# A change to a kernel

A Trainium2 kernel in raw Bass. Each change is traced through the code before it is run; then its result is given, and at the end why.

## The inputs

From the reference program:

~~~python
kernel_name = 'mk_seq_postln_d1_jaxref_r8_f21b35'
~~~

The reference program's inputs, by name, type and shape:

~~~text
L0_attn_x: float32 [8, 512, 128]
L0_attn_Wq: float32 [128, 128]
L0_attn_bq: float32 [128]
L0_attn_Wk: float32 [128, 128]
L0_attn_bk: float32 [128]
L0_attn_Wv: float32 [128, 128]
L0_attn_bv: float32 [128]
L0_attn_Wo: float32 [128, 128]
L0_attn_bo: float32 [128]
L0_ffn_wf: float32 [128, 128]
L0_ffn_uf: float32 [128, 128]
L0_ffn_bf: float32 [128]
L0_ffn_wi: float32 [128, 128]
L0_ffn_ui: float32 [128, 128]
L0_ffn_bi: float32 [128]
L0_ffn_wc: float32 [128, 128]
L0_ffn_uc: float32 [128, 128]
L0_ffn_bc: float32 [128]
L0_ffn_wo: float32 [128, 128]
L0_ffn_uo: float32 [128, 128]
L0_ffn_bo: float32 [128]
L0_ffn_in_c: float32 [128]
~~~

## The kernel

This version passes the check below.

~~~python
from contextlib import ExitStack
import concourse.bass as bass
from concourse import mybir
ALU = mybir.AluOpType
ACT = mybir.ActivationFunctionType
F32 = mybir.dt.float32
F32R = mybir.dt.float32r
T = 8
N = 512
D = 128
C = N // D
DZ = D + 1
H_TILES = 4
DVE_AHEAD, POOL_AHEAD, ACT_AHEAD = 2, 3, 5
WC = 2
DVE_NORM = [1,1,1,1,1,1,1,3]
LN_EPS = 1e-5
Z_EPS = 1e-6
WK_T, WQ_T = range(2)
WV, WO_T = range(2)
GATES = 3
BQ, BF, BI, BC, C0, BV = range(6)
COLS = 6
BK_ROW, BOUT_ROW = range(2)
HIGH, LOW, ONE = 0, 32, 64
WARM_UP = 8
def build(nc, x, xt, w_kq, w_vo_in, w_gate, w_out, rows, att_row, out):
    with ExitStack() as ctx:
        def sb(name, shape, dt=F32):
            return ctx.enter_context(nc.sbuf_tensor(name, shape, dt))
        def bank(name):
            return ctx.enter_context(nc.psum_tensor(name, [D, N], F32))
        def sem(name):
            return ctx.enter_context(nc.semaphore(name))
        x_rows = sb("x_rows", [D, T, C, D])
        x_cols = sb("x_cols", [D, T, C, D])
        wkq = sb("wkq", [D, 2 * D + COLS])
        wvo_in = sb("wvo_in", [D, 2, D])
        wgate = sb("wgate", [D, 2 * GATES, D])
        wout = sb("wout", [D, 2, D])
        col = wkq[:, 2 * D:]
        row = sb("row", [LOW + 1, 2, D])
        batt = sb("batt", [D, D])
        ident = sb("ident", [D, D])
        ones_r = sb("ones_r", [D, D], F32R)
        minus_half = sb("minus_half", [D, C])
        minus_one = sb("minus_one", [D, 1])
        half_b = sb("half_b", [D, 2])
        s0 = sb("s0", [D, 1])
        first_b = sb("first_b", [D, GATES])
        wgate_hi = sb("wgate_hi", [D, 2 * GATES, D], F32R)
        wgate_lo = sb("wgate_lo", [D, 2 * GATES, D], F32R)
        uo_half = sb("uo_half", [D, D])
        bv_wide = sb("bv_wide", [D, D])
        w_vo = sb("w_vo", [D, D])
        bias_z = sb("bias_z", [D, DZ])
        eps_z = sb("eps_z", [D, DZ])
        row_hi = sb("row_hi", [LOW + 1, 2, D], F32R)
        row_parts = sb("row_parts", [D, 2, D], F32R)
        table = sb("table", [D, 1])
        k_exp = sb("k_exp", [D, 2, C, D])
        k_rows = sb("k_rows", [D, 2, C, D])
        q_exp = sb("q_exp", [D, 2, N])
        q_relu = sb("q_relu", [D, 2, N])
        q_cols = sb("q_cols", [D, 2, C, D])
        k_pair = sb("k_pair", [D, 2, D])
        k_sum = sb("k_sum", [D, 2, D])
        xk = sb("xk", [D, 2, D])
        kvo = sb("kvo", [D, 2, DZ])
        z_inv = sb("z_inv", [D, 2, C])
        x1 = sb("x1", [D, T, C, D])
        stats = sb("stats", [D, 2 * T, C, 6])
        mean_var = sb("mean_var", [D, 2 * T, C, 2])
        var_eps = sb("var_eps", [D, 2 * T, C])
        rstd = sb("rstd", [D, 2 * T, C])
        shift = sb("shift", [D, T, C])
        x1_cols = sb("x1_cols", [D, T, C, D])
        x1_hi = sb("x1_hi", [D, 2, N], F32R)
        x1_lo = sb("x1_lo", [D, 2, N], F32R)
        th_f = sb("th_f", [D, N])
        th_i = sb("th_i", [D, N])
        th_c = sb("th_c", [D, N])
        keep = sb("keep", [D, N])
        new = sb("new", [D, N])
        s = sb("s", [D, 2, C, D])
        s_hi = sb("s_hi", [D, 2, N], F32R)
        s_lo = sb("s_lo", [D, 2, N], F32R)
        h_rows = sb("h_rows", [D, H_TILES, C, D])
        ps_k, ps_q = bank("ps_k"), bank("ps_q")
        ps_f, ps_i, ps_c = bank("ps_f"), bank("ps_i"), bank("ps_c")
        ps_x1 = bank("ps_x1")
        ps_ctx = ctx.enter_context(nc.psum_tensor("ps_ctx", [D, 2, N], F32))
        ctx_view = ps_ctx[:, :, 0:2 * DZ].rearrange("p b (c d) -> p b c d", d=DZ)
        small = ps_ctx[:, 1, 2 * DZ:3 * DZ]
        out_banks = [ps_k[:], ps_q[:], ps_ctx[:, 0, :], ps_ctx[:, 1, :], ps_x1[:], ps_f[:], ps_i[:], ps_c[:]]
        kq_in, vo_in, gate_in, out_in = sem("kq_in"), sem("vo_in"), sem("gate_in"), sem("out_in")
        row_in, batt_in = sem("row_in"), sem("batt_in")
        x_rows_in = [sem(f"x_rows_in{t}") for t in range(T)]
        x_cols_in = [sem(f"x_cols_in{t}") for t in range(T)]
        ident_ok, ones_ok, minus_one_ok, pool_c = sem("ident_ok"), sem("ones_ok"), sem("minus_one_ok"), sem("pool_c")
        vecs_ok, rows_ok, eps_z_ok, dve_c = sem("vecs_ok"), sem("rows_ok"), sem("eps_z_ok"), sem("dve_c")
        split_hi, split_lo = sem("split_hi"), sem("split_lo")
        setup_mm, bias_z_ok, w_vo_ok, first_b_ok = sem("setup_mm"), sem("bias_z_ok"), sem("w_vo_ok"), sem("first_b_ok")
        k_mm, k_exp_ok, k_ok = sem("k_mm"), sem("k_exp_ok"), sem("k_ok")
        q_mm, q_exp_ok, q_relu_ok, q_ok = sem("q_mm"), sem("q_exp_ok"), sem("q_relu_ok"), sem("q_ok")
        k_pair_ok, k_sum_ok, xk_mm, xk_ok = sem("k_pair_ok"), sem("k_sum_ok"), sem("xk_mm"), sem("xk_ok")
        kvo_mm, kvo_ok = sem("kvo_mm"), sem("kvo_ok")
        ctx_mm, z_ok, y_ok = sem("ctx_mm"), sem("z_ok"), sem("y_ok")
        y_small_ok = sem("y_small_ok")
        st_ok, agg_ok, var_ok, rstd_ok, x1_ok = sem("st_ok"), sem("agg_ok"), sem("var_ok"), sem("rstd_ok"), sem("x1_ok")
        shift_ok = sem("shift_ok")
        x1t_mm, x1c_ok, x1hi_ok, x1lo_ok = sem("x1t_mm"), sem("x1c_ok"), sem("x1hi_ok"), sem("x1lo_ok")
        f_mm, i_mm, c_mm = sem("f_mm"), sem("i_mm"), sem("c_mm")
        f_ok, i_ok, c_ok = sem("f_ok"), sem("i_ok"), sem("c_ok")
        keep_ok, new_ok, s_ok, shi_ok, slo_ok = sem("keep_ok"), sem("new_ok"), sem("s_ok"), sem("shi_ok"), sem("slo_ok")
        out_mm, h_ok, w_ok, y2_ok, stored = sem("out_mm"), sem("h_ok"), sem("w_ok"), sem("y2_ok"), sem("stored")
        y2_act_ok, wp_ok = sem("y2_act_ok"), sem("wp_ok")
        block = ctx.enter_context(nc.Block())
        def rows_of(dram, t):
            return dram[t].rearrange("(p c) d -> p c d", c=C)
        def periods():
            def inside(v):
                return v if 0 <= v < T else None
            for n in range(T + 2):
                yield inside(n + 1), inside(n), inside(n - 1), inside(n - 2)
        @block.sync
        def _(sp):
            sp.dma_start(x_cols[:, 0], xt[0]).then_inc(x_cols_in[0], 16)
            sp.dma_start(row[:], rows.partition_broadcast(LOW + 1)).then_inc(row_in, 16)
            sp.dma_start(wvo_in[:], w_vo_in).then_inc(vo_in, 16)
            sp.dma_start(x_rows[:, 0], rows_of(x, 0)).then_inc(x_rows_in[0], 16)
            sp.dma_start(batt[:], att_row.partition_broadcast(D)).then_inc(batt_in, 16)
            sp.dma_start(wgate[:], w_gate).then_inc(gate_in, 16)
            for t in range(1, T):
                sp.dma_start(x_cols[:, t], xt[t]).then_inc(x_cols_in[t], 16)
                sp.dma_start(x_rows[:, t], rows_of(x, t)).then_inc(x_rows_in[t], 16)
                if t == 1:
                    sp.dma_start(wout[:], w_out).then_inc(out_in, 16)
            for t in range(T):
                sp.wait_ge(y2_ok, sum(DVE_NORM[:t + 1]))
                sp.wait_ge(y2_act_ok, t + 1)
                sp.dma_start(rows_of(out, t), x1[:, t]).then_inc(stored, 16)
            sp.wait_ge(stored, 16 * T)
        @block.gpsimd
        def _(pool):
            nc.gpsimd.memset(minus_one[:], -1.0).then_inc(minus_one_ok, 1)
            nc.gpsimd.memset(ident[:], 0.0).then_inc(pool_c, 1)
            nc.gpsimd.memset(minus_half[:], -0.5).then_inc(pool_c, 1)
            pool.wait_ge(pool_c, 2)
            nc.gpsimd.affine_select(out=ident[:], in_=ident[:], compare_op=ALU.not_equal, fill=1.0, base=0,
                                    pattern=[[-1, D]], channel_multiplier=1).then_inc(ident_ok, 1)
            def key_sums(a):
                pool.wait_ge(k_ok, a + 1)
                if a >= 1:
                    pool.wait_ge(k_sum_ok, a)
                nc.gpsimd.tensor_tensor(k_pair[:], k_rows[:, a % 2, 0:2], k_rows[:, a % 2, 2:4], ALU.add).then_inc(k_pair_ok, 1)
                pool.wait_ge(k_pair_ok, a + 1)
                if a >= 2:
                    pool.wait_ge(kvo_mm, a - 1)
                nc.gpsimd.tensor_tensor(k_sum[:, a % 2], k_pair[:, 0], k_pair[:, 1], ALU.add).then_inc(k_sum_ok, 1)
            def reciprocal_root(n):
                pool.wait_ge(var_ok, n + 1)
                nc.gpsimd.tensor_tensor(rstd[:, n], var_eps[:, n], minus_half[:], ALU.pow).then_inc(rstd_ok, 1)
            def second_residual(t):
                pool.wait_ge(h_ok, t + 1)
                nc.gpsimd.tensor_tensor(x1[:, t, WC:], x1[:, t, WC:], h_rows[:, t % H_TILES, WC:], ALU.add).then_inc(wp_ok, 1)
            key_sums(0)
            for k, a, b, t in periods():
                if t is not None and t >= 1:
                    pool.wait_ge(shi_ok, t)
                    nc.gpsimd.tensor_tensor(s_lo[:, (t - 1) % 2], s[:, (t - 1) % 2].rearrange("p c d -> p (c d)"),
                                            s_hi[:, (t - 1) % 2].bitcast(F32), ALU.subtract).then_inc(slo_ok, 1)
                if b is not None:
                    reciprocal_root(b)
                if k is not None:
                    key_sums(k)
            for t in range(POOL_AHEAD):
                second_residual(t)
            for t in range(T):
                reciprocal_root(T + t)
                if t + POOL_AHEAD < T:
                    second_residual(t + POOL_AHEAD)
        @block.tensor
        def _(pe):
            def warm_up():
                pe.wait_ge(ones_ok, 1)
                for _ in range(WARM_UP):
                    nc.tensor.matmul(ps_f[:], ones_r[:], ones_r[:].unsqueeze(1).to_broadcast([D, C, D]),
                                     start=True, stop=True)
            def keys(a):
                if a == 0:
                    pe.wait_ge(kq_in, 16)
                pe.wait_ge(x_cols_in[a], 16)
                if a >= 1:
                    pe.wait_ge(k_exp_ok, a)
                    pe.wait_ge(k_ok, a)
                for c in range(C):
                    nc.tensor.matmul(ps_k[:, c * D:(c + 1) * D], x_cols[:, a, c], wkq[:, WK_T * D:(WK_T + 1) * D],
                                     start=(c == 0), stop=False, skip_group_check=True)
                if a == 0:
                    pe.wait_ge(rows_ok, 1)
                nc.tensor.matmul(ps_k[:], ones_r[:], row_parts[:, BK_ROW].unsqueeze(1).to_broadcast([D, C, D]),
                                 start=False, stop=True, skip_group_check=True).then_inc(k_mm, 1)
            def queries(a):
                if a >= 1:
                    pe.wait_ge(q_relu_ok, a)
                nc.tensor.matmul(ps_q[:], wkq[:, WQ_T * D:(WQ_T + 1) * D], x_cols[:, a].rearrange("p c d -> p (c d)"),
                                 start=True, stop=True).then_inc(q_mm, 1)
            def keys_x(a):
                pe.wait_ge(x_rows_in[a], 16)
                pe.wait_ge(k_ok, a + 1)
                if a >= 1:
                    pe.wait_ge(y_small_ok, a)
                for c in range(C):
                    mm = nc.tensor.matmul(small[:, 0:D], x_rows[:, a, c], k_rows[:, a % 2, c],
                                          start=(c == 0), stop=(c == C - 1))
                mm.then_inc(xk_mm, 1)
            def key_values(a):
                if a == 0:
                    pe.wait_ge(bias_z_ok, 1)
                    pe.wait_ge(w_vo_ok, 1)
                pe.wait_ge(k_sum_ok, a + 1)
                pe.wait_ge(xk_ok, a + 1)
                nc.tensor.matmul(small[:], k_sum[:, a % 2], bias_z[:], start=True, stop=False, skip_group_check=True)
                nc.tensor.matmul(small[:, 0:D], xk[:, a % 2], w_vo[:], start=False, stop=True,
                                 skip_group_check=True).then_inc(kvo_mm, 1)
            def context(b):
                pe.wait_ge(q_ok, b + 1)
                pe.wait_ge(kvo_ok, b + 1)
                if b >= 1:
                    pe.wait_ge(y_ok, b)
                for c in range(C):
                    mm = nc.tensor.matmul(ctx_view[:, c // 2, c % 2], q_cols[:, b % 2, c], kvo[:, b % 2],
                                          start=True, stop=True, skip_group_check=True)
                mm.then_inc(ctx_mm, 1)
            def x1_turned(b):
                if b == 0:
                    pe.wait_ge(ident_ok, 1)
                pe.wait_ge(x1_ok, b + 1)
                if b >= 1:
                    pe.wait_ge(x1c_ok, b)
                for c in range(C):
                    mm = nc.tensor.transpose(ps_x1[:, c * D:(c + 1) * D], x1[:, b, c], ident[:])
                mm.then_inc(x1t_mm, 1)
            gates = [(ps_f, f_ok, f_mm), (ps_i, i_ok, i_mm), (ps_c, c_ok, c_mm)]
            def gate_x_high(g, t):
                ps, used, _ = gates[g]
                if t == 0:
                    pe.wait_ge(split_lo, 1)
                if t >= 1:
                    pe.wait_ge(used, t)
                pe.wait_ge(x1hi_ok, t + 1)
                nc.tensor.matmul(ps[:], wgate_hi[:, g], x1_hi[:, t % 2], start=True, stop=False)
                nc.tensor.matmul(ps[:], wgate_lo[:, g], x1_hi[:, t % 2], start=False, stop=False)
            def gate_x_low(g, t):
                ps, _, done = gates[g]
                pe.wait_ge(x1lo_ok, t + 1)
                mm = nc.tensor.matmul(ps[:], wgate_hi[:, g], x1_lo[:, t % 2], start=False, stop=(t == 0))
                if t == 0:
                    mm.then_inc(done, 1)
            def gate_s_high(g, t):
                ps, u, last = gates[g][0], GATES + g, (t - 1) % 2
                pe.wait_ge(shi_ok, t)
                nc.tensor.matmul(ps[:], wgate_hi[:, u], s_hi[:, last], start=False, stop=False)
                nc.tensor.matmul(ps[:], wgate_lo[:, u], s_hi[:, last], start=False, stop=False)
            def gate_s_low(g, t):
                ps, _, done = gates[g]
                pe.wait_ge(slo_ok, t)
                nc.tensor.matmul(ps[:], wgate_hi[:, GATES + g], s_lo[:, (t - 1) % 2], start=False, stop=True).then_inc(done, 1)
            def gate_s(g, t):
                if t >= 1:
                    gate_s_high(g, t)
                    gate_s_low(g, t)
            def out_x(t):
                ps = out_banks[t]
                if t == 0:
                    pe.wait_ge(out_in, 16)
                    pe.wait_ge(k_ok, T)
                if t < 3:
                    pe.wait_ge(x1c_ok, t + 1)
                if t == 1:
                    pe.wait_ge(q_relu_ok, T)
                if t == 2:
                    pe.wait_ge(y_ok, T)
                    pe.wait_ge(y_small_ok, T)
                if t == 4:
                    pe.wait_ge(x1c_ok, T)
                if t >= T - GATES:
                    pe.wait_ge([f_ok, i_ok, c_ok][t - (T - GATES)], T)
                for c in range(C):
                    nc.tensor.matmul(ps[:, c * D:(c + 1) * D], x1_cols[:, t, c], wout[:, 0],
                                     start=(c == 0), stop=False, skip_group_check=True)
                nc.tensor.matmul(ps, ones_r[:], row_parts[:, BOUT_ROW].unsqueeze(1).to_broadcast([D, C, D]),
                                 start=False, stop=False, skip_group_check=True)
            def out_s(t):
                if t == 0:
                    pe.wait_ge(s_ok, T)
                for c in range(C):
                    mm = nc.tensor.matmul(out_banks[t][:, c * D:(c + 1) * D], s[:, (T - 1) % 2, c], uo_half[:],
                                          start=False, stop=(c == C - 1), skip_group_check=True)
                mm.then_inc(out_mm, 1)
            def setup_attention():
                pe.wait_ge(vo_in, 16)
                nc.tensor.matmul(ps_i[:, 0:D], wvo_in[:, WV], wvo_in[:, WO_T], start=True, stop=True,
                                 skip_group_check=True).then_inc(setup_mm, 1)
                pe.wait_ge(vecs_ok, 1)
                nc.tensor.matmul(ps_x1[:, 0:D], bv_wide[:], wvo_in[:, WO_T], start=True, stop=True,
                                 skip_group_check=True).then_inc(setup_mm, 1)
            def setup_gates():
                pe.wait_ge(gate_in, 16)
                for g in range(GATES):
                    mm = nc.tensor.matmul(ps_c[:, g:g + 1], wgate[:, GATES + g], col[:, C0:C0 + 1],
                                          start=True, stop=True, skip_group_check=True)
                mm.then_inc(setup_mm, 1)
            warm_up()
            keys(0)
            queries(0)
            setup_attention()
            for k, a, b, t in periods():
                if a == 0:
                    keys_x(a)
                    keys(k)
                    key_values(a)
                    context(a)
                    queries(k)
                    continue
                if k is not None:
                    keys(k)
                    if a == 1:
                        keys_x(a)
                    queries(k)
                if a == T - 1:
                    out_x(0)
                if t == T - 2:
                    out_x(1)
                if t == T - 1:
                    out_x(3)
                    for g in range(GATES):
                        gate_x_high(g, t)
                        gate_s_high(g, t)
                        gate_x_low(g, t)
                        if g == 0:
                            continue
                        if g == 1:
                            gate_s_low(0, t)
                        gate_s_low(g, t)
                    continue
                if t is not None:
                    for g in range(GATES):
                        gate_x_high(g, t)
                        gate_x_low(g, t)
                if a is not None and a > 1:
                    keys_x(a)
                if t == T - 2:
                    gate_s_high(0, t)
                    gate_s_high(1, t)
                    gate_s_low(0, t)
                    gate_s_low(1, t)
                elif t is not None:
                    gate_s(0, t)
                if a is not None:
                    key_values(a)
                    if a == 1:
                        setup_gates()
                if t is not None:
                    if t < T - 2:
                        gate_s(1, t)
                    gate_s(2, t)
                if a is not None:
                    context(a)
                if t == T - 2:
                    out_x(2)
                if b is not None:
                    x1_turned(b)
            out_x(4)
            for t in range(T):
                if t >= 5:
                    out_x(t)
                out_s(t)
        @block.scalar
        def _(act):
            act.dma_start(wkq[:], w_kq).then_inc(kq_in, 16)
            act.wait_ge(minus_one_ok, 1)
            nc.scalar.activation(table[:], minus_one[:], ACT.Exp)
            def key_exp(a):
                act.wait_ge(k_mm, a + 1)
                nc.scalar.activation(k_exp[:, a % 2].rearrange("p c d -> p (c d)"), ps_k[:], ACT.Exp,
                                     bias=minus_one[:, 0:1]).then_inc(k_exp_ok, 1)
            def query_exp(a):
                act.wait_ge(q_mm, a + 1)
                nc.scalar.activation(q_exp[:, a % 2], ps_q[:], ACT.Exp, bias=col[:, BQ:BQ + 1]).then_inc(q_exp_ok, 1)
                nc.scalar.activation(q_relu[:, a % 2], ps_q[:], ACT.Relu, bias=col[:, BQ:BQ + 1]).then_inc(q_relu_ok, 1)
            def tanh(ps, done, t, made, out_tile, scale, bias, ok):
                act.wait_ge(done, t + 1)
                if t >= 1:
                    act.wait_ge(made, t)
                nc.scalar.activation(out_tile[:], ps[:], ACT.Tanh, bias=bias, scale=scale).then_inc(ok, 1)
            def normalise(t):
                act.wait_ge(shift_ok, t + 1)
                for c in range(DVE_NORM[t], C):
                    ins = nc.scalar.activation(x1[:, t, c], x1[:, t, c], ACT.Identity, bias=shift[:, t, c:c + 1],
                                               scale=rstd[:, T + t, c:c + 1])
                ins.then_inc(y2_act_ok, 1)
            def xk_copy(a):
                act.wait_ge(xk_mm, a + 1)
                nc.scalar.activation(xk[:, a % 2], small[:, 0:D], ACT.Copy).then_inc(xk_ok, 1)
            def x1_high(b):
                act.wait_ge(x1t_mm, b + 1)
                nc.scalar.activation(x1_hi[:, b % 2], ps_x1[:], ACT.Copy).then_inc(x1hi_ok, 1)
            def x1_whole(b):
                act.wait_ge(x1lo_ok, b + 1)
                nc.scalar.activation(x1_cols[:, b].rearrange("p c d -> p (c d)"), ps_x1[:],
                                     ACT.Copy).then_inc(x1c_ok, 1)
            act.wait_ge(kq_in, 16)
            key_exp(0)
            query_exp(0)
            act.wait_ge(setup_mm, 1)
            nc.scalar.activation(w_vo[:], ps_i[:, 0:D], ACT.Copy).then_inc(w_vo_ok, 1)
            for k, a, b, t in periods():
                if a == 0:
                    xk_copy(a)
                if k is not None:
                    key_exp(k)
                if a == 1:
                    xk_copy(a)
                if t is not None and t >= 1:
                    act.wait_ge(s_ok, t)
                    nc.scalar.activation(s_hi[:, (t - 1) % 2], s[:, (t - 1) % 2].rearrange("p c d -> p (c d)"),
                                         ACT.Copy).then_inc(shi_ok, 1)
                if t is not None:
                    x1_whole(t)
                if k is not None:
                    query_exp(k)
                if a == 0:
                    act.wait_ge(gate_in, 16)
                    nc.scalar.activation(wgate_hi[:, 0:GATES], wgate[:, 0:GATES], ACT.Copy)
                    nc.scalar.activation(wgate_hi[:, GATES:2 * GATES], wgate[:, GATES:2 * GATES], ACT.Copy,
                                         scale=0.5).then_inc(split_hi, 1)
                if a is not None and a > 1:
                    xk_copy(a)
                if t is not None:
                    tanh(ps_f, f_mm, t, keep_ok, th_f, 0.5, half_b[:, 0:1] if t else first_b[:, 0:1], f_ok)
                    tanh(ps_i, i_mm, t, new_ok, th_i, 0.5, half_b[:, 1:2] if t else first_b[:, 1:2], i_ok)
                    tanh(ps_c, c_mm, t, new_ok, th_c, 1.0, col[:, BC:BC + 1] if t else first_b[:, 2:3], c_ok)
                if b is not None:
                    x1_high(b)
            for t in range(T + ACT_AHEAD):
                if t < T:
                    act.wait_ge(out_mm, t + 1)
                    if t >= H_TILES:
                        act.wait_ge(w_ok, t - H_TILES + 1)
                        act.wait_ge(wp_ok, t - H_TILES + 1)
                    nc.scalar.activation(h_rows[:, t % H_TILES].rearrange("p c d -> p (c d)"), out_banks[t],
                                         ACT.Tanh).then_inc(h_ok, 1)
                if t >= ACT_AHEAD:
                    normalise(t - ACT_AHEAD)
        @block.vector
        def _(dve):
            def setup():
                nc.vector.memset(ones_r[:].bitcast(F32), 1.0).then_inc(ones_ok, 1)
                nc.vector.memset(row_parts[:].bitcast(F32), 0.0).then_inc(dve_c, 1)
                nc.vector.memset(bias_z[:], 1.0).then_inc(dve_c, 1)
                nc.vector.memset(eps_z[:], Z_EPS).then_inc(dve_c, 1)
                dve.wait_ge(dve_c, 3)
                nc.vector.memset(row_parts[ONE:ONE + 1, BK_ROW].bitcast(F32), 1.0).then_inc(dve_c, 1)
                dve.wait_ge(dve_c, 4)
                dve.wait_ge(row_in, 16)
                nc.vector.tensor_copy(row_hi[LOW:LOW + 1], row[LOW:LOW + 1]).then_inc(dve_c, 1)
                nc.vector.tensor_copy(row_parts[HIGH:HIGH + 1], row[HIGH:HIGH + 1]).then_inc(dve_c, 1)
                dve.wait_ge(dve_c, 6)
                nc.vector.tensor_tensor(row_parts[LOW:LOW + 1], row[LOW:LOW + 1], row_hi[LOW:LOW + 1].bitcast(F32),
                                        ALU.subtract).then_inc(rows_ok, 1)
                dve.wait_ge(kq_in, 16)
                dve.wait_ge(ones_ok, 1)
                nc.vector.tensor_scalar(bv_wide[:], ones_r[:].bitcast(F32), col[:, BV:BV + 1], None,
                                        ALU.mult).then_inc(vecs_ok, 1)
                nc.vector.tensor_scalar(half_b[:], col[:, BF:BI + 1], 0.5, None, ALU.mult).then_inc(dve_c, 1)
                nc.vector.tensor_scalar(s0[:], col[:, C0:C0 + 1], 2.0, None, ALU.mult).then_inc(dve_c, 1)
                dve.wait_ge(batt_in, 16)
                nc.vector.tensor_scalar(eps_z[:, 0:D], batt[:], Z_EPS, None, ALU.mult).then_inc(eps_z_ok, 1)
            def setup_products():
                dve.wait_ge(setup_mm, 2)
                nc.vector.tensor_tensor(bias_z[:, 0:D], ps_x1[:, 0:D], batt[:], ALU.add).then_inc(bias_z_ok, 1)
            def first_biases():
                dve.wait_ge(setup_mm, 3)
                nc.vector.tensor_tensor(first_b[:], ps_c[:, 0:GATES], col[:, BF:BC + 1], ALU.add).then_inc(first_b_ok, 1)
                dve.wait_ge(first_b_ok, 1)
                nc.vector.tensor_scalar(first_b[:, 0:2], first_b[:, 0:2], 0.5, None, ALU.mult).then_inc(first_b_ok, 1)
            def split_low():
                dve.wait_ge(split_hi, 1)
                nc.vector.tensor_tensor(wgate_lo[:, 0:GATES], wgate[:, 0:GATES], wgate_hi[:, 0:GATES].bitcast(F32),
                                        ALU.subtract)
                g = slice(GATES, 2 * GATES)
                nc.vector.scalar_tensor_tensor(
                    wgate_lo[:, g].rearrange("p g d -> p (g d)"), wgate[:, g].rearrange("p g d -> p (g d)"), 0.5,
                    wgate_hi[:, g].rearrange("p g d -> p (g d)").bitcast(F32), ALU.mult, ALU.subtract).then_inc(split_lo, 1)
                dve.wait_ge(out_in, 16)
                nc.vector.tensor_scalar(uo_half[:], wout[:, 1], 0.5, None, ALU.mult).then_inc(dve_c, 1)
            def statistics(n, tile):
                for c in range(C):
                    st = nc.vector.bn_stats(stats[:, n, c], tile[:, c])
                st.then_inc(st_ok, 1)
            def moments(n):
                dve.wait_ge(st_ok, n + 1)
                for c in range(C):
                    ag = nc.vector.bn_aggr(mean_var[:, n, c], stats[:, n, c])
                ag.then_inc(agg_ok, 1)
            def variance(n):
                dve.wait_ge(agg_ok, n + 1)
                nc.vector.tensor_scalar(var_eps[:, n], mean_var[:, n, :, 1], LN_EPS, None, ALU.add).then_inc(var_ok, 1)
            def normalise(n, tile, done, chunks):
                dve.wait_ge(rstd_ok, n + 1)
                for c in range(chunks):
                    ins = nc.vector.tensor_scalar(tile[:, c], tile[:, c], mean_var[:, n, c, 0:1], rstd[:, n, c:c + 1],
                                                  ALU.subtract, ALU.mult)
                ins.then_inc(done, 1)
            def reciprocal_z(b):
                dve.wait_ge(ctx_mm, b + 1)
                nc.vector.reciprocal(z_inv[:, b % 2].rearrange("p (b c) -> p b c", c=2),
                                     ctx_view[:, :, :, D]).then_inc(z_ok, 1)
            def residual(b, chunks, done):
                dve.wait_ge(z_ok, b + 1)
                for c in chunks:
                    ins = nc.vector.scalar_tensor_tensor(x1[:, b, c], ctx_view[:, c // 2, c % 2, 0:D],
                                                         z_inv[:, b % 2, c:c + 1], x_rows[:, b, c, 0:D], ALU.mult, ALU.add)
                ins.then_inc(done, 1)
            def x1_low(b):
                dve.wait_ge(x1hi_ok, b + 1)
                nc.vector.tensor_tensor(x1_lo[:, b % 2], ps_x1[:], x1_hi[:, b % 2].bitcast(F32),
                                        ALU.subtract).then_inc(x1lo_ok, 1)
            def key_max(a):
                dve.wait_ge(k_exp_ok, a + 1)
                nc.vector.scalar_tensor_tensor(k_rows[:, a % 2], k_exp[:, a % 2], 1.0,
                                               ps_k[:].rearrange("p (c d) -> p c d", d=D), ALU.min,
                                               ALU.max).then_inc(k_ok, 1)
            def query_sum(a):
                dve.wait_ge(q_exp_ok, a + 1)
                dve.wait_ge(q_relu_ok, a + 1)
                nc.vector.scalar_tensor_tensor(q_cols[:, a % 2].rearrange("p c d -> p (c d)"), q_exp[:, a % 2], 1.0,
                                               q_relu[:, a % 2], ALU.min, ALU.add).then_inc(q_ok, 1)
            def key_values(a):
                if a == 0:
                    dve.wait_ge(eps_z_ok, 1)
                dve.wait_ge(kvo_mm, a + 1)
                nc.vector.tensor_tensor(kvo[:, a % 2], small[:], eps_z[:], ALU.add).then_inc(kvo_ok, 1)
            setup()
            key_max(0)
            setup_products()
            query_sum(0)
            for k, a, b, t in periods():
                if a == 0:
                    key_values(a)
                    key_max(k)
                    continue
                if b is not None:
                    reciprocal_z(b)
                    residual(b, range(C // 2, C), y_small_ok)
                    residual(b, range(C // 2), y_ok)
                    dve.wait_ge(y_ok, b + 1)
                    dve.wait_ge(y_small_ok, b + 1)
                    statistics(b, x1[:, b])
                    moments(b)
                    variance(b)
                if a == 1:
                    query_sum(a)
                if k is not None:
                    key_max(k)
                    if a > 1:
                        query_sum(k)
                if a is not None:
                    key_values(a)
                if b is not None:
                    normalise(b, x1[:, b], x1_ok, C)
                if a == 1:
                    split_low()
                    first_biases()
                    query_sum(k)
                if t is not None:
                    dve.wait_ge(f_ok, t + 1)
                    if t == 0:
                        nc.vector.tensor_scalar(keep[:], th_f[:], 1.0, s0[:, 0:1], ALU.add, ALU.mult).then_inc(keep_ok, 1)
                    else:
                        nc.vector.scalar_tensor_tensor(keep[:], th_f[:], 1.0, s[:, (t - 1) % 2].rearrange("p c d -> p (c d)"),
                                                       ALU.add, ALU.mult).then_inc(keep_ok, 1)
                    dve.wait_ge(i_ok, t + 1)
                    dve.wait_ge(c_ok, t + 1)
                    nc.vector.scalar_tensor_tensor(new[:], th_i[:], 1.0, th_c[:], ALU.add, ALU.mult).then_inc(new_ok, 1)
                    dve.wait_ge(keep_ok, t + 1)
                    dve.wait_ge(new_ok, t + 1)
                    nc.vector.scalar_tensor_tensor(s[:, t % 2].rearrange("p c d -> p (c d)"), keep[:], 0.5, new[:],
                                                   ALU.mult, ALU.add).then_inc(s_ok, 1)
                if b is not None:
                    x1_low(b)
            def second_residual(t):
                dve.wait_ge(h_ok, t + 1)
                nc.vector.tensor_tensor(x1[:, t, 0:WC], x1[:, t, 0:WC], h_rows[:, t % H_TILES, 0:WC], ALU.add).then_inc(w_ok, 1)
            def second_normalise(t):
                dve.wait_ge(rstd_ok, T + t + 1)
                nc.vector.scalar_tensor_tensor(shift[:, t], mean_var[:, T + t, :, 0], -1.0, rstd[:, T + t],
                                               ALU.mult, ALU.mult).then_inc(shift_ok, 1)
                for c in range(DVE_NORM[t]):
                    nc.vector.tensor_scalar(x1[:, t, c], x1[:, t, c], mean_var[:, T + t, c, 0:1], rstd[:, T + t, c:c + 1],
                                            ALU.subtract, ALU.mult).then_inc(y2_ok, 1)
            for t in range(DVE_AHEAD):
                second_residual(t)
            for t in range(T):
                dve.wait_ge(w_ok, t + 1)
                dve.wait_ge(wp_ok, t + 1)
                statistics(T + t, x1[:, t])
                if t + DVE_AHEAD < T:
                    second_residual(t + DVE_AHEAD)
                moments(T + t)
                if 1 <= t < T - 1:
                    second_normalise(t - 1)
                variance(T + t)
            second_normalise(T - 2)
            second_normalise(T - 1)
def kernel(**inputs):
    import numpy as np
    import concourse.bacc as bacc
    from concourse.bass_utils import run_bass_kernel_spmd
    i = {name.removeprefix("L0_"): np.asarray(a) for name, a in inputs.items()}
    x = np.ascontiguousarray(i["attn_x"])
    xt = np.ascontiguousarray(x.reshape(T, D, C, D).transpose(0, 3, 2, 1))
    def packed(*mats):
        return np.ascontiguousarray(np.stack(mats, axis=1))
    cols = packed(i["attn_bq"], i["ffn_bf"], i["ffn_bi"], i["ffn_bc"], i["ffn_in_c"], i["attn_bv"])
    arrays = {
        "x": x,
        "xt": xt,
        "w_kq": np.ascontiguousarray(np.concatenate([i["attn_Wk"].T, i["attn_Wq"].T, cols], axis=1)),
        "w_vo_in": packed(i["attn_Wv"], i["attn_Wo"].T),
        "w_gate": packed(*(i["ffn_" + n].T for n in ("wf", "wi", "wc", "uf", "ui", "uc"))),
        "w_out": packed(i["ffn_wo"].T, i["ffn_uo"].T),
        "rows": np.ascontiguousarray(np.stack([i["attn_bk"], i["ffn_bo"]])),
        "att_row": i["attn_bo"],
    }
    nc = bacc.Bacc("TRN2", target_bir_lowering=False, num_devices=1)
    aps = [nc.dram_tensor(n, a.shape, F32, kind="ExternalInput").ap() for n, a in arrays.items()]
    out = nc.dram_tensor("out", (T, N, D), F32, kind="ExternalOutput").ap()
    build(nc, *aps, out)
    return run_bass_kernel_spmd(nc, [arrays], core_ids=[0]).results[0]["out"]
~~~

## The check

Each version is built for the chip and then run in the instruction-level simulator with its race detector on. The run must end, and the outputs must be finite and agree with the reference within bounds. A version can fail by a data race, a semaphore race, a deadlock, NaN or inf, wrong values, a read of memory that it has not written, or a refusal by the build. The simulator fills memory that was never written with NaN and refuses most reads of bytes that still belong to an earlier tile.

## Change 1, to the kernel above

~~~diff
--- before.py
+++ after.py
@@ -13,7 +13,7 @@
 H_TILES = 4
 DVE_AHEAD, POOL_AHEAD, ACT_AHEAD = 2, 3, 5
 WC = 2
-DVE_NORM = [1,1,1,1,1,1,1,3]
+DVE_NORM = [0, 1, 1, 0, 1, 0, 1, 3]
 LN_EPS = 1e-5
 Z_EPS = 1e-6
 WK_T, WQ_T = range(2)
@@ -334,18 +334,11 @@
                 if t == T - 2:
                     out_x(1)
                 if t == T - 1:
-                    out_x(3)
                     for g in range(GATES):
                         gate_x_high(g, t)
-                        gate_s_high(g, t)
+                    for g in range(GATES):
                         gate_x_low(g, t)
-                        if g == 0:
-                            continue
-                        if g == 1:
-                            gate_s_low(0, t)
-                        gate_s_low(g, t)
-                    continue
-                if t is not None:
+                elif t is not None:
                     for g in range(GATES):
                         gate_x_high(g, t)
                         gate_x_low(g, t)
@@ -363,7 +356,7 @@
                     if a == 1:
                         setup_gates()
                 if t is not None:
-                    if t < T - 2:
+                    if t != T - 2:
                         gate_s(1, t)
                     gate_s(2, t)
                 if a is not None:
@@ -372,6 +365,7 @@
                     out_x(2)
                 if b is not None:
                     x1_turned(b)
+            out_x(3)
             out_x(4)
             for t in range(T):
                 if t >= 5:
~~~

### Trace

1. The hunks, in order.
 - `DVE_NORM` becomes `[0, 1, 1, 0, 1, 0, 1, 3]`. It touches the DVE/ACT chunk split of `x1[:, t]`, the counts of `y2_ok`, and the waits in the `sync` block.
 - PE, period with `t == T - 1`: `out_x(3)` leaves (bank `ps_ctx[:, 1, :]`). The gate order becomes three `gate_x_high`, then three `gate_x_low`, and the `continue` goes. Banks `ps_f`, `ps_i`, `ps_c`.
 - `if t is not None:` becomes `elif t is not None:`.
 - `if t < T - 2:` becomes `if t != T - 2:` for `gate_s(1, t)`.
 - `out_x(3)` is added after the loop, before `out_x(4)`.

2. DVE side of the new split. `second_normalise(t)` always issues `shift`, then `range(DVE_NORM[t])` chunks, each with its own `y2_ok` increment. For t=0, 3, 5 the range is empty. The increments per tile are 0,1,1,0,1,0,1,3, total 7. The `sync` block waits for prefix sums 0,1,2,2,3,3,4,7. The last equals the total, so no wait asks for more than arrives. No name in this function is bound in the loop and used after it, so an empty loop leaves no unbound name.

3. Is `sp.wait_ge(y2_ok, 0)` at t=0 a problem? It holds at once. What then holds the store of `x1[:, 0]` is `sp.wait_ge(y2_act_ok, 1)`. At t=3 the wait value is 2, as at t=2, and DVE normalises nothing in tile 3, so nothing is left uncovered. `y2_ok` is incremented by DVE alone, in queue order.

4. ACT side. `for c in range(DVE_NORM[t], C)` gives four chunks for t=0, 3, 5, three for t=1, 2, 4, 6, and one (c=3) for t=7. The largest entry is 3, so `ins` is always bound and `y2_act_ok` rises once per tile. DVE chunks 0..n-1 and ACT chunks n..3 stay disjoint.

5. New ACT accesses: chunk 0 of `x1[:, t]`, `shift[:, t, 0:1]` and `rstd[:, T + t, 0:1]` for t=0, 3, 5. Who wrote chunk 0, and who still reads it? DVE `second_residual` writes chunks 0 and 1 with `w_ok`. `statistics(T + t)` reads all four after `dve.wait_ge(w_ok, t + 1)` and `wp_ok`. Then `moments` waits `st_ok`, `variance` waits `agg_ok`, Pool waits `var_ok` and raises `rstd_ok`, DVE waits `rstd_ok` at `T + t + 1` and raises `shift_ok`, and ACT waits `shift_ok` at `t + 1`. The chain covers the residual write, the statistics read, the full `[D, C]` `rstd` write by Pool, and the full `shift[:, t]` write. ACT does not read `mean_var`. `Identity(scale*x + bias)` with `shift = -mean*rstd` is the same normalisation as the DVE form, up to rounding.

6. Store of tile 3. The DMA reads bytes last written by ACT for all chunks. `y2_act_ok >= 4` comes from the last ACT chunk. The ScalarE queue is strict FIFO by the Trainium skill's PSUM page, and those ACTIVATEs have no newly added write/read pair among themselves, since the chunks are disjoint. Residual writes by DVE and Pool are behind `shift_ok` as in step 5.

7. Could the tail now deadlock? ACT index 5 does `h(5)` and then `normalise(0)`, needing `shift_ok >= 1`. DVE raises that in its trip t=1, after `second_residual(4)`, which needs `h_ok >= 5`; ACT raised it at index 4. `second_residual(6)` in trip 3 needs `h_ok >= 7`; ACT index 6 comes after `normalise(0)` only, whose shift came in trip 1. `second_residual(7)` in trip 4 needs `h_ok >= 8`, after `normalise(1)`, whose shift comes in trip 2. No cycle. Chunk counts play no part in these waits.

8. PE loop by periods. n=7 gives a=7, b=6, t=5. n=8 gives a=None, b=7, t=6. n=9 gives only t=7. For t=0..5 both old and new conditions run `gate_s(1, t)`. For t=6 the special branch issues `gate_s` parts 0 and 1 and the condition is false, so no duplicate. For t=7 the path is: x_high 0,1,2; x_low 0,1,2; `gate_s(0, 7)` through the `elif`; `gate_s(1, 7)`; `gate_s(2, 7)`. `a` and `b` are None, so nothing else that `continue` skipped now runs.

9. Completeness for t=7. Each gate bank gets x_hi·W_hi with `start=True`, x_hi·W_lo, W_hi·x_lo with `stop=False`, s_hi·W_hi, s_hi·W_lo, then W_hi·s_lo with `stop=True` and one increment. That is six matmuls, the same set as before, and `f_mm`, `i_mm`, `c_mm` end at 8. Do the interleaved open groups clear one another? They sit in three different banks, and the skill says the clear touches only the bank of the output.

10. Waits in the new order. `gate_x_high(2, 7)` now precedes every s-product and waits `c_ok >= 7`, which is ACT's tanh for t=6 in n=8; that depends only on PE's n=8 work. `x1hi_ok >= 8` comes from `x1_high(7)` after those tanhs, needing `x1t_mm >= 8` from n=8. `x1lo_ok >= 8` comes from DVE at the end of n=8. `shi_ok >= 7` needs `s_ok >= 7`, which DVE raises in n=8, and ACT converts it at the start of its n=9. `slo_ok >= 7` comes from Pool in n=9 after `shi_ok`. None depends on a t=7 gate. ACT's `x1_whole(7)` precedes its tanhs and needs only `x1lo_ok >= 8`. No cycle.

11. Operand slots: x1_hi/x1_lo slot 1 for tile 7, s_hi/s_lo slot 0 for s(6). No later tile or state split is written into them, so the later reads in the new order meet no overwriting.

12. Moved `out_x(3)`. It has no wait of its own. Bank `ps_ctx[:, 1]`: `out_x(2)` in n=8 waited `y_ok >= 8` and `y_small_ok >= 8`, covering DVE's last reads of both context banks. The ACT and DVE reads of `small` for a=7 precede `kvo_ok >= 8`, awaited by `context(7)`. `x1_cols[:, 3]` needs `x1c_ok >= 4`: `x1_turned(7)` waited 7. The new place is later than both waits.

13. Does any reader need `out_x(3)` early? `out_s(3)` comes in the final loop after it, and only then does `out_mm` reach 4 for ACT's read of bank 3. No matmul into this bank comes between them. `out_x(4)` keeps `x1c_ok >= 8`, and `out_x(5..7)` keep `f_ok`, `i_ok`, `c_ok >= 8`.

14. Weighing. The moves keep every product exactly once, keep the banks separate and leave waits at least as strong. The riskiest new access is ACT normalising chunk 0 in place after DVE's statistics read it. `act.wait_ge(shift_ok, t + 1)` closes it through `rstd_ok`, `var_ok`, `agg_ok` and `st_ok`. The zero-valued wait is the only unusual form, and it asks for nothing. The forecast is that the version passes.

Verdict before the run: it passes the check (chance of passing: 94 in 100).

### Result

The version passed the check.

## Why change 1 passed

A near version deadlocked:

~~~text
DeadlockException: Deadlock detected!
simulate(): machine quiescent with 52 timeline(s) still parked — deadlock:
  core 0 I-1010: parked on SemWait { wait: SyncWait { sync_type: semaphore, id: 164, ant_name: Some("i_mm"), wait_mode: sem_ge_imm, wait_value: Some(8), wait_reg: None }, receive_overhead_ns: 4 }
  core 0 I-1444: parked on SemWait { wait: SyncWait { sync_type: semaphore, id: 167, ant_name: Some("i_ok"), wait_mode: sem_ge_imm, wait_value: Some(8), wait_reg: None }, receive_overhead_ns: 11 }
[cut]
~~~

From that version to this one:

~~~diff
--- before.py
+++ after.py
@@ -335,6 +335,9 @@
                     out_x(1)
                 if t == T - 1:
-                    out_x(3)
-                if t is not None:
+                    for g in range(GATES):
+                        gate_x_high(g, t)
+                    for g in range(GATES):
+                        gate_x_low(g, t)
+                elif t is not None:
                     for g in range(GATES):
                         gate_x_high(g, t)
@@ -354,5 +357,5 @@
                         setup_gates()
                 if t is not None:
-                    if t < T - 2:
+                    if t != T - 2:
                         gate_s(1, t)
                     gate_s(2, t)
@@ -363,4 +366,5 @@
                 if b is not None:
                     x1_turned(b)
+            out_x(3)
             out_x(4)
             for t in range(T):
~~~

The fragile place is the last PE period. The earlier kernel served `t == T - 1` with its own gate list and left through `continue`. The changed code falls through to the common tail, where `gate_s(1, t)` must run once for t=7. The line `if t != T - 2:` admits 7 and excludes only 6, whose `gate_s_high(1, t)` and `gate_s_low(1, t)` are issued in the special branch. For t=7, `gate_s_low` holds the only increment of gate 1, because `gate_x_low` increments only when `t == 0`.

The near version kept `if t < T - 2:` without the `continue`. At t=7 gate 1 got no state product, so `i_mm` stopped at 7. The message shows I-1010 parked on `i_mm` for 8, likely ACT's `act.wait_ge(done, t + 1)` in `tanh`. I-1444 is parked on `i_ok` for 8, which only that tanh raises; its owner is likely DVE's `dve.wait_ge(i_ok, t + 1)`, since PE stops before `out_x(6)`, in `out_s(0)`, at its wait for `s_ok` to reach 8.

The rule comes from the code: each gate semaphore needs eight increments. The move of `out_x(3)` is safe because `out_x(2)` has already waited for `y_ok` and `y_small_ok` at 8. The split list is safe through the `shift_ok` chain, and `y2_ok` totals 7, the last prefix sum.

On a chip. No chip run of this version is shown, and a pass in the simulator leaves that open.

The trace in hindsight. The forecast was right. Steps 8 and 9 decided it: `gate_s(1, 7)` runs once and `i_mm` reaches 8. Step 7 is false in three places, since `DVE_AHEAD` is 2. It says trip t=1 comes "after `second_residual(4)`, which needs `h_ok >= 5`"; it is `second_residual(3)`, needing 4. "`second_residual(6)` in trip 3" needing 7 should be `second_residual(5)`, needing 6. "`second_residual(7)` in trip 4" should be trip 5. The real waits are looser, so its finding of no cycle stands. The pass settles, for the simulator, the zero-valued wait and the tail order; no step rested on left-out lines.

To carry over. When a special last-trip branch loses its `continue`, run that trip through every later condition and count each semaphore's increments for it, since a condition written as `t < T - 2` may have relied on the skip.
